# A change to a kernel

A Trainium2 kernel in raw Bass. Each change is traced through the code before it is run; then its result is given, and at the end why.

## The inputs

From the reference program:

~~~python
kernel_name = 'mk_conv_attn_hybrid_d2_conv_nchw128_1d9f73'
~~~

The reference program's inputs, by name, type and shape:

~~~text
x: float32 [4, 128, 64, 64]
L0_conv_pe: float32 [4096, 128]
L0_conv_norm_g: float32 [128]
L0_conv_norm_b: float32 [128]
L0_conv_conv1_w: float32 [128, 1, 3, 3]
L0_conv_conv1_b: float32 [128]
L0_conv_ca1_w: float32 [32, 128]
L0_conv_ca2_w: float32 [128, 32]
L0_conv_conv2_w: float32 [128, 1, 3, 3]
L0_conv_conv2_b: float32 [128]
L0_conv_head_w: float32 [1, 128]
L0_conv_head_b: float32 [1]
L0_conv_in_proj_w: float32 [512, 128]
L0_conv_conv1d_w: float32 [256, 4]
L0_conv_conv1d_b: float32 [256]
L0_conv_x_proj_w: float32 [40, 256]
L0_conv_dt_proj_w: float32 [256, 8]
L0_conv_dt_proj_b: float32 [256]
L0_conv_A_log: float32 [256, 16]
L0_conv_D: float32 [256]
L0_conv_out_proj_w: float32 [128, 256]
L1_attn_W_qkv: float32 [128, 384]
L1_attn_W_out: float32 [128, 128]
L1_attn_b_out: float32 [128]
L1_ffn_router_w: float32 [128, 8]
L1_ffn_router_b: float32 [8]
L1_ffn_expert_w: float32 [8, 128, 128]
L1_ffn_expert_b: float32 [8, 128]
~~~

## The kernel

This version passes the check below. Parts that the changes do not touch are left out, as marked.

~~~python
import numpy as np
import concourse.bass as bass
from concourse import mybir
from contextlib import ExitStack
F32, BF16, F16, I32 = mybir.dt.float32, mybir.dt.bfloat16, mybir.dt.float16, mybir.dt.int32
ALU, ACT, AX = mybir.AluOpType, mybir.ActivationFunctionType, mybir.AxisListType
B, C, H, W = 4, 128, 64, 64
L = H * W
PS = 4
NP_ = (H // PS) * (W // PS)
TT = NP_ // 128
OFF = PS * PS
# ... lines 13 to 15 left out
CH = 512
NCH = L // CH
PW = W + 2
HEADS, DH = 4, 32
# ... lines 20 to 26 left out
        self.eng, self.sem, self.n = eng, sem, 0
# ... lines 28 to 31 left out
class Kernel:
    def __init__(self, nc, ctx, ins, out, batches=B):
# ... lines 34 to 36 left out
        def sb(name, shape, dt=F32):
            return ctx.enter_context(nc.sbuf_tensor(name, shape, dt))
        self.ident = sb("ident", [128, 128])
        self.group = sb("group", [128, 32, 4])
# ... lines 41 to 46 left out
        self.pick = sb("pick", [128, 2, HEADS, 128], F16)
# ... lines 48 to 56 left out
        self.rowmask = sb("rowmask", [128, NCH, 32], BF16)
# ... lines 58 to 73 left out
        self.ps = ctx.enter_context(nc.psum_tensor("ps", [128, 8 * CH], F32))
    def sem(self, name):
        if name not in self.sems:
            self.sems[name] = self.ctx.enter_context(self.nc.semaphore(name))
        return self.sems[name]
# ... lines 79 to 85 left out
    def load_x(self, sp, b, done):
        for i in range(4):
            sp.dma_start(self.at(X_AT + i * L // 4, L // 4), self.ins["x"][b, :, i * L // 4:(i + 1) * L // 4]).then_inc(done, 16)
        sp.wait_ge(done, 64)
    def bank(self, n, cols=CH, at=0):
        return self.ps[:, n * CH + at:n * CH + at + cols]
    def at(self, off, n):
        return self.R[:, off:off + n]
# ... lines 94 to 100 left out
    at = (t * PS + y) * n
    return tiles[:, at:at + n].rearrange("p (x h w) -> p x h w", x=PS, w=W // PS)
def setup(k):
# ... lines 104 to 109 left out
    for n, at in (("L0_conv_conv1d_b", C_CB), ("L0_conv_dt_proj_b", C_DTB), ("L0_conv_D", C_D)):
# ... lines 111 to 137 left out
    with nc.Block() as block:
        @block.sync
        def _(sp):
            sp.sem_inc(k.sem("stored"), 32)
            for dst, src in pieces:
                sp.dma_start(dst, src, allow_slow_non_contiguous=True).then_inc(loaded, 16)
            sp.wait_ge(zeroed, 6)
            for dst, src in late:
                sp.dma_start(dst, src, allow_slow_non_contiguous=True).then_inc(loaded, 16)
            k.load_x(sp, 0, k.sem("x_in"))
        @block.gpsimd
        def _(pool):
# ... lines 150 to 153 left out
            step(pool.memset(k.group[:, :, :], 0.25))
            step(pool.affine_select(out=k.group[:, :, :], in_=k.group[:, :, :], compare_op=ALU.is_ge, fill=0.0,
                                    base=0, pattern=[[-4, 32], [0, 4]], channel_multiplier=1))
            step(pool.affine_select(out=k.group[:, :, :], in_=k.group[:, :, :], compare_op=ALU.is_ge, fill=0.0,
# ... lines 158 to 164 left out
            for w in range(2):
                v = k.pick[:, w, :, 64 * w:64 * w + 64].rearrange("p h (g r) -> p h g r", g=2)
                step(pool.affine_select(out=v, in_=v, compare_op=ALU.not_equal, fill=1.0,
                                        base=0, pattern=[[-32, HEADS], [0, 2], [-1, 32]], channel_multiplier=1))
# ... lines 169 to 175 left out
            step(pool.affine_select(out=v, in_=v, compare_op=ALU.not_equal, fill=1.0,
                                    base=0, pattern=[[-32, NCH // 2], [-1, 2], [0, 32]], channel_multiplier=1))
# ... lines 178 to 196 left out
def score_and_sort(k, b):
# ... lines 198 to 231 left out
    def group(t, g):
        return t[:, g * RG * W:(g + 1) * RG * W].rearrange("p (h w) -> p h w", w=W)
    with nc.Block() as block:
        @block.sync
        def _(sp):
            pe_v = k.ins["pe"].rearrange("(t h y w x) c -> t y h w (x c)", t=TT, y=PS, w=W // PS, x=PS)
            dst = k.at(PE_AT, L).rearrange("p (t y n) -> p t y n", t=TT, y=PS)
            for t in range(TT):
                for y in range(PS):
                    for h in range(8):
                        sp.dma_start(dst[16 * h:16 * h + 16, t, y, :], pe_v[t, y, h]).then_inc(pe_in, 16)
            sp.wait_ge(pe_in, 16 * TT * PS * 8)
# ... lines 244 to 254 left out
        def _(dve):
# ... lines 256 to 259 left out
            for n in range(NCH):
# ... lines 261 to 277 left out
            def taps(i, g):
                dve.wait_ge(conv, NG * i + g + 1)
                for j in range(PT, 9):
                    if j > PT:
                        dve.wait_ge(taps_s, (NG * i + g) * (9 - PT) + (j - PT))
                    ins = dve.scalar_tensor_tensor(group(feat, g), tap(i, g, j), k.convw[:, i, j:j + 1],
                                                   group(k.ps, pair(i, g)) if j == PT else group(feat, g), ALU.mult, ALU.add)
# ... lines 285 to 320 left out
            dve.scalar_tensor_tensor(bd, rows[0][:, 0:32].unsqueeze(1).broadcast_to([128, NCH, 32]), 1.0 / OFF,
# ... lines 322 to 339 left out
        def _(act):
# ... lines 341 to 345 left out
            for g in range(NG):
                act.wait_ge(taps_s, (g + 1) * (9 - PT))
                act.activation(pad[1][:, 1 + RG * g:1 + RG * g + RG, 1:W + 1], group(feat, g), ACT.Gelu,
# ... lines 349 to 352 left out
            for g in range(NG):
                act.wait_ge(taps_s, (NG + g + 1) * (9 - PT))
                act.activation(group(feat, g), group(feat, g), ACT.Gelu, scale=ca, bias=k.cols[:, C_B2:C_B2 + 1]).then_inc(gelu[1], 1)
# ... lines 356 to 367 left out
        def _(pe):
            pe.wait_ge(gn_in, 1)
            pe.matmul(k.bank(0, 2), k.group[:, :, :].rearrange("p a b -> p (a b)"), g2, start=True, stop=True).then_inc(gn_sum, 1)
# ... lines 371 to 383 left out
            def over_channels(bank, window, rhs):
                for a in range(2):
                    for b in range(NCH // 2):
                        last = pe.matmul(bank[32 * b:32 * b + 32, :], window[:, 1 - a:33 - a], rhs(2 * b + a),
                                         start=a == 0, stop=a == 1, tile_position=(0, 32 * b))
# ... lines 389 to 440 left out
class Steps:
    def __init__(self, k, dt_bank):
        self.k, self.dt_bank = k, dt_bank
        at = [STEPS_AT]
# ... lines 445 to 462 left out
    def tensor_dt(self, pe, c):
        k = self.k
        for h in range(HD):
            last = pe.matmul(k.bank(self.dt_bank + h), k.dtw[:, h * 128:(h + 1) * 128], self.dbc[:, cols_of(c)], start=True, stop=True)
# ... lines 467 to 483 left out
    def scalar_high(self, act, c, q):
        act.activation(self.pieces[q][0:96, :], self.dbc[0:96, cols_of(c)], ACT.Copy).then_inc(self.hi_s, 1)
# ... lines 486 to 494 left out
    def pool_remainder(self, pool, c, q):
        self.pool_wait(pool, self.hi_s, c + 1)
        pool.tensor_tensor(self.rest[0:64, :], self.dbc[0:64, cols_of(c)], self.pieces[q][0:64, :], ALU.subtract).then_inc(self.r_s, 1)
# ... lines 498 to 500 left out
    def pool_softplus(self, pool, c, q, part):
# ... lines 502 to 508 left out
        if part == 2:
            self.pool_wait(pool, self.dt_s, c * 2 + 1)
            pool.tensor_tensor(halves(self.u[q]), halves(self.dt[q]), self.xc[:, :, cols_of(c)], ALU.mult).then_inc(self.dt_s, 1)
def project(k):
# ... lines 513 to 521 left out
    with nc.Block() as block:
        @block.tensor
        def _(pe):
            def xproj(c):
                pe.wait_ge(xc_s, c * HD + HD)
                pe.wait_ge(xp_ev, c + 1)
                for h in range(HD):
                    last = pe.matmul(k.bank(4), k.xpw[:, h, :], xc[:, h, cols_of(c)], start=h == 0, stop=h == HD - 1)
                last.then_inc(xp_mm, 1)
            def inproj(c):
                for h in range(HD):
                    pe.wait_ge(xi_ev, c * HD + (h + 1))
                    pe.matmul(k.bank(h), k.wx[:, h * 128:(h + 1) * 128], x1[:, cols_of(c)], start=True, stop=True).then_inc(xi_mm, 1)
                for h in range(HD):
                    pe.wait_ge(z_ev, c * HD + (h + 1))
                    pe.matmul(k.bank(2 + h), k.wz[:, h * 128:(h + 1) * 128], x1[:, cols_of(c)], start=True, stop=True).then_inc(z_mm, 1)
# ... lines 538 to 544 left out
            with pe.Fori(4, NCH) as c:
                inproj(c)
                xproj(c - 1)
            xproj(NCH - 1)
        @block.scalar
        def _(act):
            def keep_xi(c):
                for h in range(HD):
                    act.wait_ge(xi_mm, c * HD + (h + 1))
                    act.activation(xi[:, h, cols_of(c, CH, DC - 1)], k.bank(h), ACT.Copy).then_inc(xi_ev, 1)
            def silu_x(c):
                for h in range(HD):
                    act.wait_ge(tap_s, c * (HD * DC) + (HD * (DC - 1) + h + 1))
                    act.activation(xc[:, h, cols_of(c)], xc[:, h, cols_of(c)], ACT.Silu,
                                   bias=k.cols[:, C_CB + h:C_CB + h + 1]).then_inc(xc_s, 1)
            def silu_z(c):
                for h in range(HD):
                    act.wait_ge(z_mm, c * HD + (h + 1))
                    act.activation(sz[:, h, cols_of(c)], k.bank(2 + h), ACT.Silu).then_inc(z_ev, 1)
            def keep_dbc(c):
                act.wait_ge(xp_mm, c + 1)
                act.activation(dbc[:, cols_of(c)], k.bank(4), ACT.Copy).then_inc(xp_ev, 1)
            for s, n in ((xi_ev, HD), (z_ev, HD), (xp_ev, 1)):
                act.sem_inc(s, n)
            def body(c):
                keep_xi(c)
                silu_x(c - 1)
                silu_z(c)
                keep_dbc(c - 1)
            keep_xi(0)
            silu_z(0)
            body(1)
            act.wait_ge(xp_ev, 2)
            steps.scalar_high(act, 0, 0)
            body(2)
            steps.scalar_middle(act, 0, 0)
            body(3)
# ... lines 582 to 585 left out
            with act.Fori(4, NCH - 2) as c:
                body(c)
            steps.scalar_log(act, 0)
            body(NCH - 2)
            body(NCH - 1)
            silu_x(NCH - 1)
            keep_dbc(NCH - 1)
        @block.vector
        def _(dve):
            def convolve(c):
                dve.wait_ge(xi_ev, c * HD + (2 * HD))
                for t in range(DC):
                    for h in range(HD):
                        src, w, out = xi[:, h, cols_of(c, CH, t)], k.taps[:, h, t:t + 1], xc[:, h, cols_of(c)]
# ... lines 600 to 606 left out
            with dve.Fori(0, 5) as c:
                convolve(c)
            steps.vector_rounding(dve, 0)
            with dve.Fori(5, NCH) as c:
# ... lines 611 to 622 left out
def cols_of(c, n=CH, at=0):
    return slice(c * n + at, (c + 1) * n + at) if isinstance(c, int) else bass.ds(c * n + at, n)
def scan(k):
# ... lines 626 to 646 left out
    def chunks(body, eng):
        for q in range(2):
            body(q, q, True)
        with eng.Fori(1, NCH // 2 - 1) as cc:
            for q in range(2):
                body(cc * 2 + q, q, True)
        body(NCH - 2, 0, True)
        body(NCH - 1, 1, False)
    def first(c):
        return isinstance(c, int) and c == 0
    with nc.Block() as block:
        @block.tensor
        def _(pe):
            def total(c, s):
                pe.wait_ge(hp_s if pooled(s) else hv_s, count(pooled(s), c, s))
                if s == 0:
                    pe.wait_ge(fin_s, c + 1)
                    for h in range(HD):
                        pe.matmul(k.bank(6 + h), k.dmat[:, h, :], xc[:, h, cols_of(c)], start=True, stop=False)
# ... lines 666 to 668 left out
            def body(c, q, more):
                pe.wait_ge(pc_s, c + 1)
                for s in range(DS):
                    n = c * DS + s
                    pe.wait_ge(dbx_s, n + 1)
                    pe.matmul(k.bank(2 + s % 2), k.sel[:, s, :], pieces[q], start=True, stop=True).then_inc(b_mm, 1)
                    kind = pooled((s - 2) % DS)
                    pe.wait_ge(cs_s if kind else hv_s, count(kind, c, s - 2))
                    pe.matmul(k.bank(4 + s % 2), k.sel[:, DS + s, :], pieces[q], start=True, stop=True).then_inc(c_mm, 1)
                    if s >= 4:
                        total(c, s - 4)
                    elif not first(c):
                        total(c - 1, s - 4 + DS)
                    if more and s == 0:
                        pe.wait_ge(rx_s, c * 2 + 2)
                        steps.tensor_dt(pe, c + 1)
            chunks(body, pe)
            for s in range(DS - 4, DS):
                total(NCH - 1, s)
        @block.scalar
        def _(act):
            def body(c, q, more):
                act.wait_ge(dt_s, c * 2 + 1)
                for s in range(DS):
                    act.wait_ge(sc_s, c * (2 * DS) + (2 * s + 2))
                    for h in range(HD):
                        act.activation(halves(da[s % 4])[:, h, :], halves(dt[q])[:, h, :], ACT.Exp,
                                       scale=k.amat[:, h, s:s + 1]).then_inc(da_s, 1)
                    if pooled(s):
                        act.wait_ge(c_mm, c * DS + (s + 1))
                        act.wait_ge(hp_s, count(True, c, s - 4))
                        act.activation(cs[s % 4], k.bank(4 + s % 2), ACT.Copy).then_inc(cs_s, 1)
                    if more and s == 0:
                        steps.scalar_high(act, c + 1, 1 - q)
                    if more and s == 2:
                        steps.scalar_abs_exp(act, c + 1)
                    if more and s == 3:
                        steps.scalar_middle(act, c + 1, 1 - q)
                    if more and s == 7:
                        steps.scalar_one_plus(act, c + 1)
                    if more and s == 10:
                        steps.scalar_log(act, c + 1)
            chunks(body, act)
        @block.gpsimd
        def _(pool):
            def wait(sem, value):
                steps.pool_wait(pool, sem, value)
            def body(c, q, more):
                for s in range(DS):
                    wait(sc_s, c * (2 * DS) + (2 * s + 2 + 8))
                    pool.tensor_copy(k.hlast[:, s, :, :], halves(hb[s % 4])[:, :, CH - 1:CH]).then_inc(hl_s, 1)
                    if pooled(s):
                        wait(cs_s, count(True, c, s))
                        wait(y_mm, c * DS + (s + 1))
                        pool.tensor_tensor(halves(g[s % 4]), halves(hb[s % 4]), cs[s % 4].unsqueeze(1).broadcast_to([128, HD, CH]),
                                           ALU.mult).then_inc(hp_s, 1)
                    if more and s == 0:
                        steps.pool_remainder(pool, c + 1, 1 - q)
                    if more and s == 5:
                        steps.pool_low(pool, c + 1, 1 - q)
                    if more and s in (10, 11, 12):
                        steps.pool_softplus(pool, c + 1, 1 - q, (10, 11, 12).index(s))
# ... lines 731 to 734 left out
            chunks(body, pool)
        @block.vector
        def _(dve):
# ... lines 738 to 743 left out
            def finish(c):
                dve.wait_ge(y_mm, c * DS + (DS + 4))
                dve.tensor_tensor(sz[:, :, cols_of(c)], k.bank(6, 2 * CH).rearrange("p (h n) -> p h n", h=HD), sz[:, :, cols_of(c)],
                                  ALU.mult).then_inc(fin_s, 1)
            def body(c, q, more):
                inject(c, q, 0)
                for s in range(DS):
                    dve.wait_ge(hl_s, c * DS + (s - 3 + DS))
                    kind = pooled((s - 4) % DS)
                    dve.wait_ge(hp_s if kind else hv_s, count(kind, c, s - 4))
                    dve.wait_ge(dbx_s, c * DS + (s + 1 + 2))
                    for h in range(HD):
                        dve.wait_ge(da_s, c * (2 * DS) + (2 * s + h + 1))
                        dve.tensor_tensor_scan(halves(hb[s % 4])[:, h, :], halves(da[s % 4])[:, h, :], halves(dbx[s % 2])[:, h, :],
                                               k.hlast[:, s, h, :], ALU.mult, ALU.add).then_inc(sc_s, 1)
                        if h == 0 and s < DS - 1:
                            if s >= 1:
                                dve.wait_ge(sc_s, c * (2 * DS) + (2 * s + 8))
                            inject(c, q, s + 1)
                    if not pooled(s):
                        dve.wait_ge(c_mm, c * DS + (s + 1))
                        dve.wait_ge(y_mm, c * DS + (s + 1))
                        dve.wait_ge(sc_s, c * (2 * DS) + (2 * s + 2 + 8))
                        dve.tensor_tensor(halves(g[s % 4]), halves(hb[s % 4]), k.bank(4 + s % 2).unsqueeze(1).broadcast_to([128, HD, CH]),
                                          ALU.mult).then_inc(hv_s, 1)
                    if more and s == 8:
                        steps.vector_rounding(dve, c + 1)
                    if s == 2 and not first(c):
                        finish(c - 1)
# ... lines 773 to 779 left out
            chunks(body, dve)
            finish(NCH - 1)
    k.clear()
T_AT = 20480
def unsort(k, b):
# ... lines 785 to 789 left out
    with nc.Block() as block:
        @block.sync
        def _(sp):
            for i in range(4):
                sp.dma_start(x[:, i * 1024:(i + 1) * 1024], k.ins["x"][b, :, i * 1024:(i + 1) * 1024]).then_inc(x_in, 16)
# ... lines 795 to 801 left out
        def _(pe):
            for i in range(NT):
                u, o = i // OFF, i % OFF
                for h in range(HD):
                    first = u * 128 * OFF + o
                    last = pe.matmul(k.ps[:, i * 128:(i + 1) * 128], y[:, h, first:first + 127 * OFF + 1:OFF], k.outw[:, h, :],
# ... lines 808 to 861 left out
QF_AT, KF_AT, KH_AT, KL_AT, QH_AT, QL_AT = 0, 4096, 8192, 10240, 40960, 24576
QS_AT, KS_AT, V_AT, SUM_AT, RL_AT = 0, 32768, 16384, 26624, 43008
S_MV, S_SSQ, S_MAX, S_SC, S_U, S_PART, S_WARM = 0, 100, 102, 104, 106, 112, 149
def stack_heads(k, sp, to, high_at, low_at, high_groups, a, b, done):
    hi, lo = (k.at(at, L // 2).bitcast(F16) for at in (high_at, low_at))
    stack = k.at(to, 2 * L).bitcast(F16).rearrange("p (h n) -> p h n", h=HEADS)
    for g in range(4):
        src = hi if g in high_groups else lo
        for h in range(HEADS):
            sp.dma_start(stack[32 * g:32 * g + 32, h, a:b], src[32 * h:32 * h + 32, a:b]).then_inc(done, 16)
def qkv(k):
# ... lines 873 to 877 left out
    hi = [k.at(a, L // 2).bitcast(F16) for a in (KH_AT, QH_AT)]
    lo = [k.at(a, L // 2).bitcast(F16) for a in (KL_AT, QL_AT)]
    v = k.at(V_AT, L)
    qstack = k.at(QS_AT, 2 * L).bitcast(F16).rearrange("p (h n) -> p h n", h=HEADS)
# ... lines 882 to 884 left out
    part = S[:, S_PART:S_PART + 4 * NCH].rearrange("p (w m c) -> p w m c", w=2, m=2)
# ... lines 886 to 889 left out
    with nc.Block() as block:
        @block.tensor
        def _(pe):
            for i in range(NT):
                pe.wait_ge(tn_s, i + 1)
                last = pe.transpose(k.ps[:, i * 128:(i + 1) * 128], tn[:, i * 128:(i + 1) * 128], k.ident[:, :])
                if i % 4 == 3:
                    last.then_inc(tr, 1)
            for m in (K_, Q_):
                at = (1 - m) * C
                for c in range(NCH):
                    if m == K_:
                        pe.wait_ge(tr_ev, NG)
                    else:
                        pe.wait_ge(sq_s, c + 1)
                    pe.matmul(k.bank(c), k.wqkv[:, at:at + C], tnt[:, c * CH:(c + 1) * CH], start=True, stop=True).then_inc(mm, 1)
            for g in range(NG):
                pe.wait_ge(sq_s, NCH + g + 1)
                for i in range(4 * g, 4 * g + 4):
                    last = pe.matmul(k.ps[:, i * 128:(i + 1) * 128], tnt[:, i * 128:(i + 1) * 128], k.wqkv[:, 2 * C:3 * C], start=True, stop=True)
                last.then_inc(vmm, 1)
            pe.wait_ge(split_s, 2)
            for h in range(HEADS):
                pe.wait_ge(vev, h + 1)
                for w, src in enumerate((hi[Q_], lo[Q_])):
                    last = pe.matmul(k.bank(h), k.pick[:, w, h, :], src[:, 0:CH], start=w == 0, stop=w == 1)
                last.then_inc(q0_mm, 1)
            pe.wait_ge(root_s, 3)
            pe.wait_ge(vev, 5)
            pe.matmul(k.bank(4, 1)[0:1, :], u, k.ones[:, 0:1], start=True, stop=True).then_inc(umm, 1)
        @block.scalar
        def _(act):
            def root(m):
                act.wait_ge(ss_s, m + 1)
                act.activation(sc[:, m:m + 1], ssq[:, m:m + 1], ACT.Sqrt).then_inc(root_s, 1)
            normalize(k, None, act, TN_AT, T_AT, 1e-5)
            for g in range(NG):
                act.wait_ge(tr, g + 1)
                act.activation(tnt[:, g * CH:(g + 1) * CH], k.bank(g), ACT.Copy).then_inc(tr_ev, 1)
            for m in (K_, Q_):
                for c in range(NCH):
                    act.wait_ge(mm, m * NCH + c + 1)
                    act.activation(full[m][:, c * CH:(c + 1) * CH], k.bank(c), ACT.Copy).then_inc(kept, 1)
                    act.activation(square[m][:, c * CH:(c + 1) * CH], k.bank(c), ACT.Square,
                                   accum_out=part[:, 0, m, c:c + 1]).then_inc(sq_s, 1)
                    if m == Q_ and c == 2:
                        root(K_)
            root(Q_)
            for g in range(NG):
                act.wait_ge(vmm, g + 1)
                act.activation(v[:, g * CH:(g + 1) * CH], k.bank(g), ACT.Copy).then_inc(vev, 1)
            act.wait_ge(split_s, 3)
            for h in range(HEADS):
                act.wait_ge(q0_mm, h + 1)
                act.activation(qstack[:, h, 0:CH], k.bank(h), ACT.Copy).then_inc(k.sem("q0_stacked"), 1)
        @block.vector
        def _(dve):
            normalize(k, dve, None, TN_AT, T_AT, 1e-5)
            step = Chain(dve, k.sem("v_chain"))
            def split(m, a, b):
                step(dve.tensor_scalar(hi[m][:, a:b], full[m][:, a:b], sc[:, m:m + 1], None, ALU.mult))
                dve.scalar_tensor_tensor(lo[m][:, a:b], full[m][:, a:b], sc[:, m:m + 1], hi[m][:, a:b], ALU.mult, ALU.subtract)\
                    .then_inc(split_s, 1)
            for m in (K_, Q_):
                for c in range(NCH):
                    dve.wait_ge(sq_s, m * NCH + c + 1)
                    dve.reduce_max(part[:, 1, m, c:c + 1], square[m][:, c * CH:(c + 1) * CH], axis=AX.X).then_inc(k.sem("maxima"), 1)
                dve.wait_ge(k.sem("maxima"), (m + 1) * NCH)
                dve.reduce_sum(ssq[:, m:m + 1], part[:, 0, m, :], axis=AX.X).then_inc(ss_s, 1)
                step(dve.reduce_max(mx[:, m:m + 1], part[:, 1, m, :], axis=AX.X))
                s, x = sc[:, m:m + 1], mx[:, m:m + 1]
                dve.wait_ge(root_s, m + 1)
                step(dve.tensor_scalar(s, s, 1e-12, None, ALU.max))
                step(dve.reciprocal(s, s))
                step(dve.scalar_tensor_tensor(x, x, s, s, ALU.mult, ALU.mult))
                step(dve.tensor_scalar(s, s, SPLIT, None, ALU.mult))
                dve.wait_ge(kept, (m + 1) * NCH)
                if m == K_:
                    split(m, 0, L)
                else:
                    split(m, 0, CH)
                    split(m, CH, L)
            dve.tensor_tensor(u, mx[:, 0:1], mx[:, 1:2], ALU.mult).then_inc(root_s, 1)
            dve.wait_ge(umm, 1)
            dve.tensor_scalar(k.flag[0:1, 0:1], k.bank(4, 1)[0:1, :], (SAFE / SCALE) ** 2 / C, None, ALU.is_gt).then_inc(k.sem("flag"), 1)
        @block.sync
        def _(sp):
            sp.wait_ge(split_s, 1)
            stack_heads(k, sp, KS_AT, KH_AT, KL_AT, (0, 2), 0, L, stacked)
            sp.wait_ge(stacked, 4 * HEADS * 16)
    k.clear()
def attend(k):
    qs, ks = (k.at(a, 2 * L).bitcast(F16).rearrange("p (h n) -> p h n", h=HEADS) for a in (QS_AT, KS_AT))
    v, ao = k.at(V_AT, L), k.at(TNT_AT, L)
    probs = [k.at(8192 + i * 2 * CH, 2 * CH) for i in range(8)]
    acc = [k.at(SUM_AT + i * 2 * CH, 2 * CH) for i in range(2)]
    rl = k.at(RL_AT, CH)
    NJ, NPAIR = L // 128, 2 * (L // 128)
    s_mm, exp_s, pv_s, acc_s, l_mm, l_s, norm_s = (k.sem(n) for n in (
        "scores_mm", "probs_ready", "pv_mm", "probs_summed", "sums_mm", "sums_inverse", "chunk_normed"))
    O, LS = 6, 7
    group = [p % 3 for p in range(NPAIR - 1)] + [1]
    direct = [j for j in range(NJ) if j % 6 == 5]
    NA = NPAIR - 2 * len(direct)
    def summed(c, p):
        before, p = (0, p + NPAIR) if p < 0 else (NA, p)
        return c * NA + (before + sum(i // 2 not in direct for i in range(p + 1)))
    def tensor(pe):
        def ones_by(t, start, stop):
            for h in range(HEADS):
                last = pe.matmul(k.ps[32 * h:32 * h + 32, LS * CH:(LS + 1) * CH], k.ones[:, 0:32],
                                 t[h // 2][:, (h % 2) * CH:(h % 2 + 1) * CH], start=start, stop=stop, tile_position=(0, 32 * h))
            return last
        def weigh(c, j):
            pe.wait_ge(exp_s, c * NPAIR + (2 * j + 2 + 3))
            if j == 0:
                pe.wait_ge(norm_s, c + 1)
            if j in direct:
                ones_by([probs[(2 * j + a) % 8] for a in range(2)], j == direct[0], False)
            for h in range(HEADS):
                last = pe.matmul(k.ps[32 * h:32 * h + 32, O * CH:(O + 1) * CH], v[:, j * 128 + 32 * h:j * 128 + 32 * h + 32],
                                 probs[(2 * j + h // 2) % 8][:, (h % 2) * CH:(h % 2 + 1) * CH],
                                 start=j == 0, stop=j == NJ - 1, tile_position=(0, 32 * h))
            last.then_inc(pv_s, 1)
        def finish(c):
            pe.wait_ge(acc_s, summed(c, NPAIR - 1))
            ones_by(acc, False, True).then_inc(l_mm, 1)
        def body(c, first):
            for j in range(NJ):
                for a in range(2):
                    p = 2 * j + a
# ... lines 1021 to 1028 stand in the diff
                    if p == 2 and not first:
                        finish(c - 1)
                if j in (3, 4):
                    weigh(c, 2 * j - 6)
                    weigh(c, 2 * j - 5)
                if j >= 5:
                    weigh(c, j - 1)
        body(0, True)
        pe.wait_ge(k.sem("q_rest"), 4 * HEADS * 16)
        with pe.Fori(1, NCH) as c:
            body(c, False)
        weigh(NCH - 1, NJ - 1)
        finish(NCH - 1)
    def scalar(act):
        act.sem_inc(exp_s, 3)
        k.ready_table(act, ACT.Exp, 1)
        with act.Fori(0, NCH) as c:
            for p in range(NPAIR):
                act.wait_ge(s_mm, c * NPAIR + (p + 1))
                act.wait_ge(pv_s, c * NJ + (p // 2 + 1))
                act.wait_ge(acc_s, summed(c, p - 8))
                act.activation(probs[p % 8], k.bank(2 * group[p], 2 * CH), ACT.Exp, scale=SCALE / SPLIT ** 2).then_inc(exp_s, 1)
    def vector(dve):
        dve.sem_inc(pv_s, 4)
        dve.sem_inc(acc_s, NA)
        dve.sem_inc(norm_s, 1)
        with dve.Fori(0, NCH) as c:
            for p in range(NPAIR):
                if p // 2 in direct:
                    continue
                dve.wait_ge(exp_s, c * NPAIR + (p + 1 + 3))
                if p < 2:
                    dve.tensor_copy(acc[p % 2], probs[p % 8]).then_inc(acc_s, 1)
                else:
                    dve.wait_ge(acc_s, summed(c, p) - 2)
                    dve.tensor_tensor(acc[p % 2], acc[p % 2], probs[p % 8], ALU.add).then_inc(acc_s, 1)
            dve.wait_ge(l_mm, c + 1)
            dve.reciprocal(rl, k.bank(LS)).then_inc(l_s, 1)
            dve.wait_ge(l_s, c + 1)
            dve.wait_ge(pv_s, c * NJ + (NJ + 4))
            dve.tensor_tensor(ao[:, bass.ds(c * CH, CH)], k.bank(O), rl, ALU.mult).then_inc(norm_s, 1)
    return tensor, scalar, vector
def attend_guarded(k):
    qs, ks = (k.at(a, 2 * L).bitcast(F16).rearrange("p (h n) -> p h n", h=HEADS) for a in (QS_AT, KS_AT))
    v, ao = k.at(V_AT, L), k.at(TNT_AT, L)
    probs = [k.at(8192 + i * 2 * CH, 2 * CH) for i in range(4)]
    mb = k.at(12288, HEADS * CH).rearrange("p (h n) -> p h n", h=HEADS)
    diag, mcol = k.at(14336, 128), k.small[:, 150:151]
    acc = [k.at(SUM_AT + i * 2 * CH, 2 * CH) for i in range(2)]
    rl = k.at(RL_AT, CH)
    NJ, NPAIR, NR = L // 128, 2 * (L // 128), HEADS * CH // 128
    row_mm, max_s, diag_s, spread_mm, mb_s, s_mm, shift_s, exp_s, pv_s, acc_s, l_mm, l_s, norm_s = (k.sem(n) for n in (
        "rows_mm", "max_ready", "diag_ready", "max_spread", "max_saved", "scores_mm", "shifted", "probs_ready", "pv_mm",
        "probs_summed", "sums_mm", "sums_inverse", "chunk_normed"))
    O, LS = 6, 7
    def tensor(pe):
        def weigh(c, j):
            pe.wait_ge(exp_s, c * NPAIR + (2 * j + 2))
            for h in range(HEADS):
                last = pe.matmul(k.ps[32 * h:32 * h + 32, O * CH:(O + 1) * CH], v[:, j * 128 + 32 * h:j * 128 + 32 * h + 32],
                                 probs[(2 * j + h // 2) % 4][:, (h % 2) * CH:(h % 2 + 1) * CH],
                                 start=j == 0, stop=j == NJ - 1, tile_position=(0, 32 * h))
            last.then_inc(pv_s, 1)
        pe.wait_ge(k.sem("q_rest"), 4 * HEADS * 16)
        with pe.Fori(0, NCH) as c:
            pe.wait_ge(norm_s, c + 1)
            for r in range(NR):
                h, i = r // 4, r % 4
                pe.wait_ge(mb_s, c * NR + (r + 1))
                for g in range(NCH):
                    last = pe.matmul(k.bank(g), qs[:, h, bass.ds(c * CH + 128 * i, 128)], ks[:, h, g * CH:(g + 1) * CH],
                                     start=True, stop=True)
                last.then_inc(row_mm, 1)
                pe.wait_ge(diag_s, c * NR + (r + 1))
                pe.matmul(k.bank(0, 128), k.ones[:, :], diag, start=True, stop=True).then_inc(spread_mm, 1)
            pe.wait_ge(mb_s, c * NR + (NR + 1))
            for j in range(NJ):
                for a in range(2):
                    p = 2 * j + a
                    pe.wait_ge(shift_s, c * NPAIR + (p + 1 if p >= 3 else 3))
                    for e in range(2):
                        h = 2 * a + e
                        last = pe.matmul(k.bank(2 * (p % 3) + e), ks[:, h, j * 128:(j + 1) * 128], qs[:, h, bass.ds(c * CH, CH)],
                                         start=True, stop=True)
                    last.then_inc(s_mm, 1)
                if j >= 1:
                    weigh(c, j - 1)
            weigh(c, NJ - 1)
            pe.wait_ge(acc_s, c * NPAIR + NPAIR)
            for h in range(HEADS):
                last = pe.matmul(k.ps[32 * h:32 * h + 32, LS * CH:(LS + 1) * CH], k.ones[:, 0:32],
                                 acc[h // 2][:, (h % 2) * CH:(h % 2 + 1) * CH], start=True, stop=True, tile_position=(0, 32 * h))
            last.then_inc(l_mm, 1)
    def scalar(act):
        with act.Fori(0, NCH) as c:
            for p in range(NPAIR):
                act.wait_ge(shift_s, c * NPAIR + (p + 1 + 3))
                act.activation(probs[p % 4], probs[p % 4], ACT.Exp, scale=SCALE / SPLIT ** 2).then_inc(exp_s, 1)
    def vector(dve):
        dve.sem_inc(mb_s, 1)
        dve.sem_inc(shift_s, 3)
        dve.sem_inc(pv_s, 2)
        dve.sem_inc(norm_s, 1)
        with dve.Fori(0, NCH) as c:
            for r in range(NR):
                h, i = r // 4, r % 4
                dve.wait_ge(row_mm, c * NR + (r + 1))
                dve.reduce_max(mcol, k.ps[:, :], axis=AX.X).then_inc(max_s, 1)
                dve.wait_ge(max_s, c * NR + (r + 1))
                dve.tensor_scalar(diag, k.ident[:, :], mcol, None, ALU.mult).then_inc(diag_s, 1)
                dve.wait_ge(spread_mm, c * NR + (r + 1))
                dve.tensor_copy(mb[:, h, 128 * i:128 * i + 128], k.bank(0, 128)).then_inc(mb_s, 1)
            dve.wait_ge(mb_s, c * NR + (NR + 1))
            def add(p):
                dve.wait_ge(exp_s, c * NPAIR + (p + 1))
                if p < 2:
                    dve.tensor_copy(acc[p], probs[p % 4]).then_inc(acc_s, 1)
                else:
                    dve.wait_ge(acc_s, c * NPAIR + (p - 1))
                    dve.tensor_tensor(acc[p % 2], acc[p % 2], probs[p % 4], ALU.add).then_inc(acc_s, 1)
            for p in range(NPAIR):
                a = p % 2
                dve.wait_ge(s_mm, c * NPAIR + (p + 1))
                dve.wait_ge(pv_s, c * NJ + (p // 2 + 1))
                if p >= 4:
                    dve.wait_ge(acc_s, c * NPAIR + (p - 3))
                dve.tensor_tensor(probs[p % 4].rearrange("p (e n) -> p e n", e=2),
                                  k.bank(2 * (p % 3), 2 * CH).rearrange("p (e n) -> p e n", e=2),
                                  mb[:, 2 * a:2 * a + 2, :], ALU.subtract).then_inc(shift_s, 1)
                if p >= 1:
                    add(p - 1)
            add(NPAIR - 1)
            dve.wait_ge(l_mm, c + 1)
            dve.reciprocal(rl, k.bank(LS)).then_inc(l_s, 1)
            dve.wait_ge(l_s, c + 1)
            dve.wait_ge(pv_s, c * NJ + (NJ + 2))
            dve.tensor_tensor(ao[:, bass.ds(c * CH, CH)], k.bank(O), rl, ALU.mult).then_inc(norm_s, 1)
            dve.wait_ge(norm_s, c + 2)
    return tensor, scalar, vector
def attention_out(k):
    nc = k.nc
    t1, ao, ot = k.at(T_AT, L), k.at(TNT_AT, L), k.at(0, L)
    o_mm, o_ev, t_mm, t_s = k.sem("outproj_mm"), k.sem("outproj_ready"), k.sem("tokens_tr"), k.sem("tokens_ready")
    with nc.Block() as block:
        @block.tensor
        def _(pe):
            for c in range(NCH):
                pe.matmul(k.bank(c), k.wout[:, :], ao[:, cols_of(c)], start=True, stop=True).then_inc(o_mm, 1)
            for g in range(NT // 4):
                pe.wait_ge(o_ev, g + 1)
                for i in range(4):
                    at = g * CH + 128 * i
                    last = pe.transpose(k.bank(g, 128, 128 * i), ot[:, at:at + 128], k.ident[:, :])
                last.then_inc(t_mm, 1)
        @block.scalar
        def _(act):
            for c in range(NCH):
                act.wait_ge(o_mm, c + 1)
                act.activation(ot[:, cols_of(c)], k.bank(c), ACT.Identity, bias=k.cols[:, C_BO:C_BO + 1]).then_inc(o_ev, 1)
        @block.vector
        def _(dve):
            for g in range(NT // 4):
                dve.wait_ge(t_mm, g + 1)
                dve.tensor_tensor(t1[:, g * CH:(g + 1) * CH], t1[:, g * CH:(g + 1) * CH], k.bank(g), ALU.add).then_inc(t_s, 1)
                dve.wait_ge(t_s, g + 1)
                tile_stats(k, dve, g, TN_AT, T_AT)
    k.clear()
def attention(k):
    guarded, bounded = attend_guarded(k), attend(k)
    with k.nc.Block() as block:
        @block.sync
        def _(sp):
            stack_heads(k, sp, QS_AT, QH_AT, QL_AT, (0, 1), CH, L, k.sem("q_rest"))
            sp.wait_ge(k.sem("q_rest"), 4 * HEADS * 16)
        @block.tensor
        def _(pe):
            need = pe.value_load(k.flag[0:1, 0:1], min_val=0, max_val=1)
            with pe.If(need == 1):
                guarded[0](pe)
            with pe.Else():
                bounded[0](pe)
            pe.drain()
        @block.scalar
        def _(act):
            need = act.value_load(k.flag[0:1, 0:1], min_val=0, max_val=1)
            with act.If(need == 1):
                guarded[1](act)
            with act.Else():
                bounded[1](act)
            act.drain()
        @block.vector
        def _(dve):
            need = dve.value_load(k.flag[0:1, 0:1], min_val=0, max_val=1)
            with dve.If(need == 1):
                guarded[2](dve)
            with dve.Else():
                bounded[2](dve)
            dve.drain()
    k.clear()
    attention_out(k)
def ffn(k, b):
    nc = k.nc
    t1, tn, tnt, img = k.at(T_AT, L), k.at(TN_AT, L), k.at(0, L), k.at(X1_AT, L)
    E0 = 8192
    names = ("ex", "c1", "oh1", "e2", "oh2", "gate", "tmp")
    small = {n: k.at(E0 + i * 256, NT * NE).rearrange("p (i e) -> p i e", e=NE) for i, n in enumerate(names)}
    gpad = k.at(E0 + 2048, NT * 32).rearrange("p (i e) -> p i e", e=32)
    gt = k.at(E0 + 3072, 1024)
    lt = k.at(E0 + 8448, 2 * CH)
    cols = k.at(E0 + 4096, 256)
    m1, m2, den = (cols[:, i * NT:(i + 1) * NT] for i in range(3))
    prod = [k.at(E0 + 4352 + i * 1024, NE * C).rearrange("p (e c) -> p e c", e=NE) for i in range(4)]
    tn_s, tr, tr_ev, lg, lc, ex_s = (k.sem(n) for n in ("ln_done", "tr_done", "tnt_ready", "logits_mm", "logits_ready", "exp_done"))
    gp, gz, gtm, gte = (k.sem(n) for n in ("gates_ready", "gates_zero", "gates_tr", "gates_out"))
    emm, ml, hs, ts, fm, fe, out_s = (k.sem(n) for n in (
        "experts_mm", "weighted", "halved", "tile_added", "final_tr", "final_out", "stored"))
    NG = NT // 4
    def pair(i):
        return (i + 1) % 4
    def spread(col):
        return col.unsqueeze(2).broadcast_to([128, NT, NE])
    with nc.Block() as block:
        @block.tensor
        def _(pe):
            for i in range(NT):
                pe.wait_ge(tn_s, i + 1)
                last = pe.transpose(k.ps[:, i * 128:(i + 1) * 128], tn[:, i * 128:(i + 1) * 128], k.ident[:, :])
                if i % 4 == 3:
                    last.then_inc(tr, 1)
            for a in range(2):
                pe.wait_ge(tr_ev, 4 * a + 4)
                for q in range(4):
                    last = pe.matmul(k.bank(a)[32 * q:32 * q + 32, :], k.routw[:, :], tnt[:, cols_of(4 * a + q)],
                                     start=True, stop=True, tile_position=(0, 32 * q))
                last.then_inc(k.sem("logits_t"), 1)
            for a in range(2):
                pe.wait_ge(k.sem("logits_kept"), a + 1)
                for i in range(4):
                    last = pe.transpose(k.bank(2 + a, 128, 128 * i), lt[:, a * CH + 128 * i:a * CH + 128 * i + 128], k.ident[:, :])
            last.then_inc(lg, 1)
            def experts(i):
                for hb in range(2):
                    last = pe.matmul(k.bank(2 * pair(i) + hb), tnt[:, i * 128:(i + 1) * 128],
                                     k.expw[:, hb * 4:hb * 4 + 4, :].rearrange("p e c -> p (e c)"), start=True, stop=True)
                last.then_inc(emm, 1)
            pe.wait_ge(lc, 1)
            for i in range(3):
                experts(i)
            pe.wait_ge(gp, 1)
            for q in range(NT // 4):
                last = pe.transpose(k.bank(q // 4, 128, 128 * (q % 4)), gpad[:, 4 * q:4 * q + 4, :].rearrange("p i e -> p (i e)"), k.ident[:, :])
            last.then_inc(gtm, 1)
            pe.wait_ge(gte, 1)
            experts(3)
            for i in range(4, NT):
                pe.wait_ge(ml, i - 3)
                experts(i)
# ... lines 1286 to 1371 left out
        def _(sp):
            with sp.If(b < B - 1):
                k.load_x(sp, (b + 1) % B, k.sem("x_in"))
            sp.wait_ge(fe, NG // 2)
            sp.dma_start(k.out[b, :, 0:L // 2], img[:, 0:L // 2]).then_inc(out_s, 16)
            sp.wait_ge(fe, NG)
            sp.dma_start(k.out[b, :, L // 2:L], img[:, L // 2:L]).then_inc(out_s, 16)
    k.clear(but=1)
def program(nc, ins, out):
    with ExitStack() as ctx:
        k = Kernel(nc, ctx, ins, out)
        setup(k)
        with nc.Fori(0, B) as b:
# ... lines 1385 to 1391 left out
        with nc.Block() as block:
            @block.sync
            def _(sp):
                sp.wait_ge(k.sem("stored"), 32)
# ... lines 1396 to 1413 left out
~~~

## The check

Each version is built for the chip and then run in the instruction-level simulator with its race detector on. The run must end, and the outputs must be finite and agree with the reference within bounds. A version can fail by a data race, a semaphore race, a deadlock, NaN or inf, wrong values, a read of memory that it has not written, or a refusal by the build. The simulator fills memory that was never written with NaN and refuses most reads of bytes that still belong to an earlier tile.

## Change 1, to the kernel above

~~~diff
--- before.py
+++ after.py
@@ -1021,8 +1021,9 @@
                     pe.wait_ge(exp_s, c * NPAIR + (p + (2 if p in (1, NPAIR - 1) else 1)))
                     for e in range(2):
                         h = 2 * a + e
-                        last = pe.matmul(k.bank(2 * group[p] + e), ks[:, h, j * 128:(j + 1) * 128],
-                                         qs[:, h, cols_of(c)], start=True, stop=True)
+                        for t in range(4):
+                            last = pe.matmul(k.bank(2 * group[p] + e)[32 * t:32 * t + 32, :], ks[:, h, j * 128 + 32 * t:j * 128 + 32 * t + 32],
+                                             qs[:, h, cols_of(c)], start=True, stop=True, tile_position=(0, 32 * t))
                     last.then_inc(s_mm, 1)
                     if p == 1 and not first:
                         weigh(c - 1, NJ - 1)
~~~

### Trace

1. Hunk at 1021, inside `body(c, first)` of `attend`'s `tensor`. One score matmul per `e` (128 stationary columns, 128 output partitions) becomes four, `t` = 0..3. Each takes 32 columns of `ks[:, h, ...]` and writes partitions 32t..32t+31 of bank `2 * group[p] + e` at `tile_position=(0, 32 * t)`. The `qs` operand, `start=True, stop=True` and `last.then_inc(s_mm, 1)` stay. Touched: banks 0 to 5, `ks`, `qs`, `s_mm`. Nothing is added on other engines.

2. Is the arithmetic the same? Before, output partition m held the sum over 128 rows of `ks[:, h, j*128 + m]` times `qs`. Now partition 32t + r takes column j*128 + 32t + r, the same m. First trip j=0, t=0: columns 0..31 to partitions 0..31. Middle trip j=16, t=2: columns 2112..2143 to partitions 64..95. Last j=31, t=3: 3968+96 = 4064..4095 to partitions 96..127. `ks` is 2L fp32 words seen as F16, so 4L elements over 4 heads, 4096 columns each. The last slice ends exactly at the edge. All 128 partitions of both banks are covered for the Exp that reads `k.bank(2 * group[p], 2 * CH)`.

3. Are the operands legal? Both inputs start at partition 0 with K = 128, so the row position is 0. Output starts are 0, 32, 64, 96, matching the column positions. The Trainium skill (TensorE: Matmul & The Clock Gate) requires the column tile to equal the output's start partition, which holds. Output width is 512 fp32, one bank. Both operands are F16. The view `k.bank(n)[32*t:32*t+32, :]` has the same form as `bank[32 * b:32 * b + 32, :]` in `over_channels`. Column tiling with full-height K is also what `weigh` does with `v[:, j * 128 + 32 * h:...]`.

4. Can four `start=True` matmuls into one bank spoil each other? The skill's PSUM page gives the cleared region as the bank times the quadrants written. Each write covers one distinct quadrant, clears only that quadrant's bits and overwrites. Nothing accumulates afterwards. Distinct column tiles may touch one bank at once; the forbidden case is distinct row tiles, and every row position here is 0 with all 128 rows. No collision arises among the four.

5. Does one increment cover eight matmuls? For pair p, `last` is e=1, t=3. The TensorE page says matmuls complete in program order even when column tiles overlap, so this increment comes after the other seven. The count remains one per pair: ScalarE waits for `c * NPAIR + (p + 1)`, so 1 at c=0 p=0, 33 at c=0 p=32, 512 at c=7 p=63. No extra increment comes from the inner loop.

6. Are the first of the new writes still behind the Exp that read their banks? The wait on `exp_s` stands before the `e` loop, and ScalarE seeds 3. For p=3 (group 0) it asks 4, one Exp done, pair 0, the previous user of banks 0 and 1. For p=31 (group 1) it asks 32, 29 done, pairs 0..28; pair 28 was the last in group 1. For p=63 (group 1) it asks 65, 62 done, pairs 0..61; the previous group 1 pair is 61. At c=1, p=0 asks 65, 62 done, and group 0 was last used by pair 60. At p=1 it asks 64 + 3 = 67, all 64 done, including pair 63. At p=2 it asks 67 too, covering pair 62 in group 2. All eight writes inherit these waits.

7. Do names collide? `t` is a parameter inside `ones_by`, a separate scope, and the printed part of `body` uses no other `t`. `last` is taken again from the inner loop before `then_inc`. `weigh` and `ones_by` set their own `last`.

8. Neighbours on the queue: `weigh` writes bank 6 and `ones_by` bank 7, outside 0..5, so their open accumulation groups keep their bits. Reads of `ks` were finished by the `stacked` wait in `qkv`; the first chunk of `qs` is written by ScalarE in that earlier block. `q_rest` is still awaited before `Fori(1, NCH)`. No new bytes are read.

9. Could it hang or be too large? Score matmuls per chunk go from 128 to 512 in one loop body. No wait is added, so no cycle can appear. The dynamic offset is the same `cols_of(c)` with the same four head bases; the growth costs issue and fetch time, not order.

10. Weighing: no fault found. The riskiest new access is the set of column-tile writes t=0..2 that carry no increment of their own; `last.then_inc(s_mm, 1)` on the last-issued matmul closes them through in-order completion. The forecast is a pass, with a small residue for the enlarged loop body.

Verdict before the run: it passes the check (chance of passing: 93 in 100).

### Result

The version was refused by the build.

~~~text
AssertionError: matmul with a register-addressed operand needs every operand at partition 0; out starts at partition 32
  line 1204, in attention: @block.tensor
  line 1210, in _: bounded[0](pe)
  line 1040, in tensor: body(c, False)
  line 1025, in body: last = pe.matmul(k.bank(2 * group[p] + e)[32 * t:32 * t + 32, :], ks[:, h, j * 128 + 32 * t:j * 128 + 32 * t + 32],
~~~

## Trying a fix

The message refuses a matmul that has a register-addressed operand while its `out` starts at partition 32. The line at 1040, `body(c, False)`, runs under `pe.Fori(1, NCH)`, so `cols_of(c)` returns a `bass.ds` and `qs[:, h, cols_of(c)]` is addressed by a register. The slice `[32 * t:32 * t + 32, :]` added by the change starts at partition 32 when t=1; t=0 still starts at 0. `body(0, True)`, traced earlier, has an integer c and was not refused; `weigh` shifts its output too, but reads only fixed addresses. Step 9 called the dynamic offset harmless. The repair must give chunks 1 to 7 fixed `qs` addresses while keeping the column tiles. A Python loop over c does this for every score matmul without a new buffer or copy. The matmuls of `attend_guarded` that use `bass.ds` have outputs at partition 0.

~~~diff
--- before.py
+++ after.py
@@ -1037,5 +1037,5 @@
         body(0, True)
         pe.wait_ge(k.sem("q_rest"), 4 * HEADS * 16)
-        with pe.Fori(1, NCH) as c:
+        for c in range(1, NCH):
             body(c, False)
         weigh(NCH - 1, NJ - 1)
~~~

With an integer c, `cols_of(c)` is a plain slice and every wait count a constant, as in `body(0, True)`, which was traced without refusal. The order of instructions and increments on TensorE is the same, and the other engines keep their own loops. The new risk is size: each chunk holds 512 score matmuls plus 152 in `weigh`, `ones_by` and `finish`, so about 4650 are written out for seven chunks inside the `Else`. A pass is likely. Chance of passing: 86 in 100.

The patched version passed the check.

The run confirms that the build accepts all eight chunks with fixed `qs` addresses and that the outputs agree in the simulator; the patched version was not run on a chip. The patch cures the fault for the check and keeps every column tile in `attend`. It gives up TensorE's `Fori`: 664 matmuls per chunk are now written out for seven chunks, in place of one loop body.

## Why change 1 failed

The rule is the builder's: a register address on one matmul operand requires every operand, the output included, to start at partition 0. Before the change this held for the score matmuls, since the whole-bank output `k.bank(2 * group[p] + e)` starts there although `qs` moved with `c`. Column tiles are allowed in `weigh` inside the same loop because `v`, `probs` and its output have fixed addresses.

On a chip. The build refuses this version, so no program exists and nothing reaches a chip.

The trace in hindsight. Step 3 went wrong. It called the operands legal from widths, dtype, start partitions and two precedents: "Column tiling with full-height K is also what `weigh` does". It did not ask whether those precedents had a register-addressed operand. `weigh` has none, and the `rhs` of `over_channels` is passed in by lines left out, so it could settle nothing about this combination.

Step 9 came within reach of the place: "The dynamic offset is the same `cols_of(c)`". It took an unchanged operand as harmless, although its combination with a nonzero output partition was new. The printed code held both halves, `bass.ds` in `cols_of` and `32 * t`.

The printed matmuls that visibly use a register offset, such as the row scores of `attend_guarded`, write from partition 0. That pattern was a warning and not a proof. The counts in steps 5 and 6 and the 128 to 512 in step 9 recount correctly. The patched version keeps those waits and counts, TensorE's with an integer `c`. Step 8 has a false wording: the `stacked` wait ends the DMAs that write `ks`, not reads of it; the refusal does not turn on that. Step 10 was wrong to find no fault: it carried on the gap of steps 3 and 9, and looked for risk only in completion order and in the size of the loop body.

To carry over. When a change moves any operand of a matmul, the output included, off partition 0, as a column tile can, check whether any operand's address comes from a register, such as a `Fori` index. This builder refuses a matmul with a register-addressed operand unless every operand starts at partition 0, so a precedent with static operands does not clear it.
